# A change to a kernel

A Trainium2 kernel in raw Bass. Each change is traced through the code before it is run; then its result is given, and at the end why.

## The inputs

From the reference program:

~~~python
kernel_name = 'mk_xattn_ffn_d2_seqx_r4_5add20'
~~~

The reference program's inputs, by name, type and shape:

~~~text
x: float32 [4, 512, 256]
ctx_1024: float32 [4, 512, 256]
L0_xattn_W_diff: float32 [256, 256]
L0_xattn_b_diff: float32 [256]
L0_xattn_ln_g: float32 [256]
L0_xattn_ln_b: float32 [256]
L0_xattn_W1: float32 [1024, 256]
L0_xattn_b1: float32 [1024]
L0_xattn_W2: float32 [256, 1024]
L0_xattn_b2: float32 [256]
L0_ffn_W_in: float32 [256, 256]
L0_ffn_b_in: float32 [256]
L0_ffn_W_gate: float32 [256, 8]
L0_ffn_b_gate: float32 [8]
L0_ffn_W1: float32 [8, 256, 1024]
L0_ffn_b1: float32 [8, 1024]
L0_ffn_W2: float32 [8, 1024, 256]
L0_ffn_b2: float32 [8, 256]
L0_ffn_W_out: float32 [256, 256]
L0_ffn_b_out: float32 [256]
L1_xattn_Wq: float32 [256, 256]
L1_xattn_bq: float32 [256]
L1_xattn_Wk: float32 [256, 256]
L1_xattn_bk: float32 [256]
L1_xattn_Wv: float32 [256, 256]
L1_xattn_bv: float32 [256]
L1_xattn_Wo: float32 [256, 256]
L1_xattn_bo: float32 [256]
L1_ffn_w_red: float32 [256, 16]
L1_ffn_wg: float32 [8, 16]
L1_ffn_W1: float32 [8, 256, 512]
L1_ffn_b1: float32 [8, 512]
L1_ffn_W2: float32 [8, 512, 256]
L1_ffn_b2: float32 [8, 256]
~~~

## The kernel

This version passes the check below. Parts that the changes do not touch are left out, as marked.

~~~python
import numpy as np
import concourse.bass as bass
from concourse import mybir
from contextlib import ExitStack
from itertools import islice
F32 = mybir.dt.float32
F32R = mybir.dt.float32r
F16 = mybir.dt.float16
I32 = mybir.dt.int32
U32 = mybir.dt.uint32
ALU = mybir.AluOpType
ACT = mybir.ActivationFunctionType
AX = mybir.AxisListType
NB, TB, P, D = 4, 4, 128, 256
NT = NB * TB
S = 512
E = 8
TOK = 128
N0 = (2 * NT * P + E * (TOK - 1)) // TOK
N1 = (NT * P + E * (TOK - 1)) // TOK
H0, H1 = 1024, 512
NH, HD = 16, 16
WS = 64.0
K = 1024
# ... lines 25 to 30 stand in the diff
LATE = 0, 0, 6, 6
RP = 3
PL = 0, 0, 0, 4
LL = 0, 0, 2, 2
P_ORDER = 4, 5, 3, 0, 1, 2, 6, 7, 8, 9, 10, 11, 12, 13, 14, 15
P_SLOTS = "p0", "p1", "p2", "p3", "p4", "p5", "p6", "w1", "w3", "w4", "p7", "w2", "w5"
P_AT = {i: k for k, i in enumerate(P_ORDER)}
BANK = {i: i for i in range(8)} | {"p0": 0, "p2": 2}
class Waits:
    def __init__(self, eng):
        self.eng, self.seen = eng, {}
    def wait_ge(self, sem, value):
        if value > self.seen.get(sem.name, 0):
            self.eng.wait_ge(sem, value)
            self.seen[sem.name] = value
class Steps:
    def __init__(self, sem):
        self.sem, self.n, self.last = sem, {}, None
    def up(self, name):
        self.n[name] = self.n.get(name, 0) + 1
        self.last = (self.sem(name), self.n[name])
# ... lines 52 to 55 left out
        self.mm, self.ev, self.before = (full, use), (out, use), (out, use - 1)
class Ring:
# ... lines 58 to 64 left out
    def skip(self, n):
        self.at += n
    def ahead(self):
# ... lines 68 to 73 left out
def weave(*gens):
    gens = [g for g in gens if g is not None]
    while gens:
        for g in list(gens):
            if next(g, gens) is gens:
                gens.remove(g)
def beside(main, *sides, drain=True):
    due = [0.0] * len(sides)
    for _ in main:
        for i, (side, rate) in enumerate(sides):
            due[i] += rate
            while due[i] >= 1:
                due[i] -= 1
                next(side, None)
    for side, _ in sides:
        weave(side if drain else None)
def pause(n):
    for _ in range(n):
        yield
def chain(*gens):
    for g in gens:
        yield from g
def nothing():
    return iter(())
class Zone:
    def __init__(self, nc, start, length):
        self.nc, self.start, self.end, self.at = nc, start, start + length, start
    def __call__(self, name, *shape, dt=F32):
        t = self.nc.alloc_sbuf_tensor_at(name, list(shape), dt, offset=self.at)
# ... lines 103 to 108 left out
def build(nc, a, out):
    ctx = ExitStack()
    with ctx:
        sems = {}
        def sem(name):
            if name not in sems:
                sems[name] = ctx.enter_context(nc.semaphore("s_" + name))
            return sems[name]
        b0 = nc.sbuf_base + (-nc.sbuf_base) % 64
        PZ = Zone(nc, b0, 40 * K)
        WA = Zone(nc, PZ.end, 20 * K)
        SZ = Zone(nc, WA.end, 19 * K)
        MZ = Zone(nc, SZ.end, 128 * K)
# ... lines 122 to 184 left out
        SRS = [nc.alloc_sbuf_tensor_at(f"SRs{i}", [128, CH], F32, offset=o) for i, o in enumerate(stage)]
# ... lines 186 to 193 left out
        b2m0 = nc.alloc_sbuf_tensor_at("b2m0", [128, E * D], F32, offset=WA.start)
        SRW = [nc.alloc_sbuf_tensor_at(f"SRW{i}", [128, CH], F32, offset=WA.start + 4 * i * K) for i in range(3)]
        SRD = [nc.alloc_sbuf_tensor_at(f"SRD{i}", [128, CH], F32, offset=MZ.start + (64 + 4 * i) * K) for i in range(6, 12)]
        SRD.append(nc.alloc_sbuf_tensor_at("SRD12", [128, CH], F32, offset=FZ.start + 12 * K))
        assert FZ.start + 16 * K <= nc.sbuf_usable_end
        class Experts:
            def __init__(self, L, starts, hc, n, func, b1, b2, te, rings, rows=None):
                self.L, self.hc, self.n, self.func, self.b1, self.b2, self.te = L, hc, n, func, b1, b2, te
                n1, n2 = E * 128, E * D
                def blocks(name, n, os):
                    return [nc.alloc_sbuf_tensor_at(f"{name}{L}_{i}", [128, n], F16, offset=o) for i, o in enumerate(os)]
# ... lines 205 to 231 left out
        class Routing:
            def __init__(self, L, ns, n, small, big, te, gi, di):
# ... lines 234 to 236 left out
                self.M, self.Mc, self.ms = small(f"M{L}", 128, 4, E, dt=F16), small(f"Mc{L}", 128, E, dt=F16), small(f"ms{L}", 128, E)
# ... lines 238 to 245 left out
        GB = [nc.alloc_sbuf_tensor_at(f"GB{b}", [128, 4, 2, D], F32, offset=MZ.start + (32 + 8 * b if b < 2 else 96 + 8 * b) * K) for b in range(NB)]
# ... lines 247 to 249 left out
        AT = Zone(nc, MZ.start, 128 * K)
# ... lines 251 to 258 left out
        MT_off, QHL_off, CX_off = WA.start + 18 * K, AT.at, AT.at + 4 * K
        QHL = [AT("QHL0", 128, 2, S, dt=F32R)]
        CX = AT("CX", 128, 4, D)
        QHL.append(nc.alloc_sbuf_tensor_at("QHL1", [128, 2, S], F32R, offset=AT.at))
# ... lines 263 to 265 left out
        MTR = nc.alloc_sbuf_tensor_at("MTR", [128, S], F32R, offset=MT_off)
# ... lines 267 to 269 left out
        OS = [nc.alloc_sbuf_tensor_at(f"OS{i}", [128, S], F32, offset=o) for i, o in enumerate((Win_off, Wout_off))]
        kd = nc.dram_tensor("kd", (NB, 2, 128, 2, S), F32, kind="Internal").ap()
        qd = nc.dram_tensor("qd", (NB, 2, 128, 2, S), F32, kind="Internal").ap()
        md = nc.dram_tensor("md", (NB, NH, S), F32, kind="Internal").ap()
        vd = nc.dram_tensor("vd", (NB, 128, 4, NH, 32), F32, kind="Internal").ap()
        BZ = Zone(nc, bc_off, 5 * K)
        b1m1, wgT, wgt = BZ("b1m1", 128, 32), BZ("wgT", 16, E), BZ("wgt", E, 64)
        lgz1, top1, idxu1 = BZ("lgz1", 128, NT, E), BZ("top1", 128, NT, 8), BZ("idxu1", 128, NT, 8)
        scr = BZ("scr", 128, NT, 2)
        tei1 = [BZ(f"tei1_{i}", 1, N1) for i in range(3)]
        exz = BZ("exz", 128, NT, E)
        lng1 = [stats(BZ, f"g{i}", 4) for i in range(2)]
        HZ1 = Zone(nc, MZ.start + 16 * K, 16 * K)
        HL1 = HZ1("HL1", 128, 4, 2 * D, dt=F16)
        R1 = Routing(1, 1, N1, HZ1, HZ1, tei1, gi1, di1)
        VA_off = MZ.start + 80 * K
        SR1 = [nc.alloc_sbuf_tensor_at(f"SR1_{i}", [128, CH], F32, offset=VA_off + 4 * K * i) for i in range(2)]
        SR1 += [nc.alloc_sbuf_tensor_at(f"SR1_{i + 2}", [128, CH], F32, offset=last_zone + 4 * K * i) for i in range(4)]
        SR2 = [nc.alloc_sbuf_tensor_at(f"SR2_{i}", [128, CH], F32, offset=VA_off + 4 * K * i) for i in range(4)]
        XT1 = nc.alloc_sbuf_tensor_at("XT1", [128, 2, S], F32, offset=QHL_off)
        XR1 = nc.alloc_sbuf_tensor_at("XR1", [16, S], F32, offset=MT_off)
        EZ1 = Split2(Zone(nc, WA.start, 18 * K), Zone(nc, SZ.start, 16 * K))
        b2m1 = EZ1("b2m1", 128, E * D)
        E1 = Experts(1, [[o, o + 8 * K] for o in (MZ.start + 32 * K, MZ.start + 48 * K)] + [[MZ.start + 64 * K, last_zone]], 4, N1, ACT.Gelu, b1m1, b2m1, tei1, EZ1,
                     rows=Split2(Zone(nc, MZ.start, 16 * K), *EZ1.zones))
        PB = [ctx.enter_context(nc.psum_tensor(f"pb{i}", [128, 1024], F32)) for i in range(4)]
        bank_ap = {i: PB[i // 2][:, i % 2 * 512:i % 2 * 512 + 512] for i in range(8)}
        xv = a["x"].rearrange("b (t p) d -> b p t d", p=128)
        cv = a["ctx_1024"].rearrange("b (t p) d -> b p t d", p=128)
        ov = out.rearrange("b (t p) d -> p (b t) d", p=128)
        ring_of, uses = {}, {}
        for name, ids, total in (
                ("T", [0, 1], 8 * NB + 2), ("S", [2, 3, 4], 14 * NB), ("Y", [5, 6, 7], 23 * NB + 4),
                ("eX0", [0, 1], N0), ("eU0", [2, 3, 4], 2 * N0), ("eD0", [5, 6, 7], N0), ("cT", [4, 5], 2 * NB), ("cY", [6, 7], 4 * NB),
                ("M", [0, 1, 2, 3], (64 + 2 + 4 + 3 + 6) * NB + 7 * (NB - 1) + 1), ("S2", [4, 5, 6], 64 * NB), ("o", [7], 4 * NB), ("R", [4, 5, 6, 7], 7 + 2),
                ("eX1", [0, 1], N1), ("eU1", [2, 3, 4], N1), ("eD1", [5, 6, 7], N1)):
            ring_of[name] = ids, [uses.get(BANK[i], 0) for i in ids], total
            for k, i in enumerate(ids):
                uses[BANK[i]] = uses.get(BANK[i], 0) + (total + len(ids) - 1 - k) // len(ids)
        def ring(name):
# ... lines 310 to 363 left out
        def nop(*_):
# ... lines 365 to 367 left out
        def order(p):
            p["start"]()
            kvs = chain(*[p["kv"](b) for b in range(NB)])
            h0 = chain(p["pre"](0), p["s_exp"](0))
# ... lines 372 to 375 left out
            sp0 = p["split"]("a")
            next(sp0)
            p["loads2"]()
            beside(h0, (kvs, 1.0), drain=False)
            sp1 = p["split"]("m")
            pres = chain(*[p["moe_pre"](b) for b in range(NB - 1)])
            last = p["moe_pre"](NB - 1)
            for b in range(NB):
                if b == 2:
                    next(sp1)
                weave(chain(p["pre"](b + 1), p["s_exp"](b + 1)) if b + 1 < NB else None, p["rest"](b),
                      p["mlp"](b - 1) if b else kvs, None if b else sp0, chain(pause(LATE[b]), islice(pres, PRES[b])),
                      chain(pause(LATE[b]), islice(sp1, 16)) if b == 3 else None)
                if b == 0:
                    p["tables"]()
                if b == 1:
                    p["gate_weights"]()
            sp1 = chain(sp1, p["split"]("p"))
            m3 = p["mlp"](NB - 1)
            beside(islice(m3, 8), (pres, 1.0), drain=False)
            beside(m3, (pres, 2.0), (sp1, 2.0), drain=False)
            beside(last, (pres, 1.0), (islice(sp1, 21), 1.14), drain=False)
            p["route"](R0)
            weave(islice(sp1, 6))
            ex = p["experts"](E0)
            next(ex)
            weave(islice(sp1, 6))
            weave(islice(ex, 1))
            weave(sp1)
            weave(ex)
            p["combine_begin"]()
            mix = [p["combine"](b) for b in range(NB)]
            for g in mix:
                next(g)
            p["clear"](0)
            weave(mix[0])
            p["norms"]([0])
            beside(chain(*mix[1:]), (p["qprep"](0), QR))
            p["first_loaded"]()
            weave(p["load_v"](0))
# ... lines 416 to 440 stand in the diff
            p["route"](R1)
            ex = p["experts"](E1)
            next(ex)
            weave(down)
            weave(ex)
            p["finish"]()
        def sync_program(sync):
            w = Waits(sync)
            n = {}
            bO, M, S2, s2 = ring("o"), ring("M"), ring("S2"), []
            def load(name, o, i):
                n[name] = n.get(name, 0) + 16
                return sync.dma_start(o, i).then_inc(sem("d_" + name), 16)
            def start():
                load("x0", X[:, 0:4, :], xv[0])
                load("c", CT[:, :, :], cv[0])
# ... lines 457 to 495 left out
            def split(tag):
# ... lines 497 to 520 left out
                ahead = {"a": 2, "p": 10, "m": 3, "o": 2}.get(tag, len(ring))
# ... lines 522 to 525 left out
                for i in range(ahead):
                    fetch(i)
                yield
                for i in range(len(chunks)):
                    yield
                    if i + ahead < len(chunks):
                        fetch(i + ahead)
                    yield
            def experts(M):
                yield
                if M.L == 0:
                    yield
                    b2 = a["L0_ffn_b2"].rearrange("e d -> (e d)")
                    for half, i in ((1, 2), (0, 13)):
                        w.wait_ge(*lo_token("p", i))
                        load("b2", b2m0[:, half * CH:half * CH + CH], b2[half * CH:half * CH + CH].partition_broadcast(128))
            def combine(b):
# ... lines 543 to 548 left out
            def qprep(b):
# ... lines 550 to 565 left out
            def load_half(b, half):
                sl = slice(4 * half, 4 * half + 4)
                for c in range(2):
                    w.wait_ge(sem(f"d_kw{c}"), 16 * (b + 1))
                if b >= 2:
                    for k in s2[64 * (b - 2) + 32 * half + 29:64 * (b - 2) + 32 * half + 32]:
                        w.wait_ge(*k.ev)
                sv = kd[b].rearrange("q (j r b) c n -> j q r (b c) n", j=2, r=16)
                for j in range(2):
                    for g, x in enumerate((0, 1, 0)):
                        r0 = 64 * j + 16 * g
                        load(f"ks{b % 2}{half}", KS[b % 2][r0:r0 + 16, sl, :].bitcast(F32), sv[j, x][:, sl])
            def load_v(b):
                w.wait_ge(sem("d_vw"), 16 * (b + 1))
                if b >= 2:
                    w.wait_ge(bO.banks[0][2], bO.base[0] + 4 * (b - 1))
                load(f"va{b % 2}", VA[b % 2][:, :, :, :], vd[b])
                yield
            def clear(i):
                w.wait_ge(sem("rows"), 1)
                for j in range(2):
                    load(f"one{i}", KS[i][64 * j + 48:64 * j + 49, :, :].bitcast(F32),
                         MTR[64:65, :].bitcast(F32).unsqueeze(1).to_broadcast([1, 8, S]))
                load_half(i, 0)
# ... lines 590 to 600 stand in the diff
                            yield
                    w.wait_ge(*M.take().ev)
                    load("md", md[b][8 * half:8 * half + 8], MTR[0:8, :].bitcast(F32))
                    w.wait_ge(sem("d_md"), n["md"])
                    for j in range(2):
                        load(f"qm{b % 2}{half}", QS[b % 3][64 * j + 48:64 * j + 49, 4 * half:4 * half + 4, :].bitcast(F32),
                             md[b].rearrange("(s j) n -> j s n", j=2)[j:j + 1, 4 * half:4 * half + 4])
                    yield
            def attend_loads():
                w.wait_ge(sem("xo"), NB)
                load("we", b1m1[:, :], a["b1m1"])
                load("we", wred[:, :, :], a["wred"])
                load("we", wg8[:, :], a["L1_ffn_wg"])
            def attend(b, tails):
                def tail():
                    yield from pause(4)
                    M.skip(1)
                    yield from pause(GAP + 1)
                    for c in range(2):
                        M.take()
                        yield from pause(GAP)
                    for t in range(4):
# ... lines 623 to 633 stand in the diff
                yield from pause(GAP)
                w.wait_ge(sem("xg"), b + 1)
                load("hx", rows[:, :, D:2 * D], X[:, 4 * b:4 * b + 4, :])
                for n in (GAP, GAP, GAP + 1):
                    M.skip(1)
                    yield from pause(n)
                M.skip(1)
                yield from pause(GAP + 1)
                for _ in range(2):
                    M.skip(1)
                    yield from pause(GAP)
                w.wait_ge(sem("scr"), b + 1)
                load("hs", rows[:, :, 2 * D:2 * D + 2], scr[:, 4 * b:4 * b + 4, :])
            def attend_done():
                w.wait_ge(*lo_token("n"))
                w.wait_ge(bO.banks[0][2], bO.base[0] + 4 * NB)
                load("b2", b2m1[:, :], a["L1_ffn_b2"].rearrange("e d -> (e d)").partition_broadcast(128))
            def finish():
# ... lines 652 to 658 stand in the diff
            w = Waits(pe)
            T, Sx, Y, psum_m = ring("T"), ring("S"), ring("Y"), ring("M")
            o, cT, cY, S2, R = ring("o"), ring("cT"), ring("cY"), ring("S2"), ring("R")
            et, lt, placed_at, vw_done, wg_done = {}, {}, {}, {}, {}
            def fill(r, n):
                if n:
                    w.wait_ge(*r.ahead().before)
                    w.wait_ge(sem("idh"), 1)
                for _ in range(n):
                    pe.matmul(r.ahead().ap[:, 0:S], identh[:, :], identh[:, :].unsqueeze(1).to_broadcast([128, 4, 128]), start=True, stop=True)
            def transpose4(r, tiles):
                k = r.take()
                w.wait_ge(*k.before)
                for i, t in enumerate(tiles):
                    ins = pe.transpose(k.ap[0:t.shape[1], i * 128:(i + 1) * 128], t, ident[:, :])
                ins.then_inc(k.full, 1)
# ... lines 675 to 773 left out
            def moe_pre(b):
# ... lines 775 to 803 left out
            def tables():
# ... lines 805 to 812 left out
            def gate_weights():
# ... lines 814 to 823 left out
            def ranks(r, b, y):
# ... lines 825 to 827 left out
                w.wait_ge(sem("tables"), 1)
# ... lines 829 to 848 left out
            def route(r):
                if r is R1:
                    for x in (S2, o):
                        x.rest(w)
                y = Y if r is R0 else R
# ... lines 854 to 859 left out
                if r is R0:
# ... lines 861 to 863 left out
            def experts(M):
# ... lines 865 to 899 left out
                def down(j):
# ... lines 901 to 922 left out
                for j in range(M.n + lag):
                    ups = up(j) if j < M.n else nothing()
                    downs = down(j - lag) if j >= lag else nothing()
# ... lines 926 to 928 left out
                    weave(ups, downs)
# ... lines 930 to 938 left out
            def combine(b):
# ... lines 940 to 947 left out
                    k = cY.take()
                    w.wait_ge(*k.before)
                    for c in range(2):
                        ins = pe.matmul(k.ap[:, 0:D], MT[b % 2][:, c, t * 128:(t + 1) * 128], Wout[:, c, :], start=c == 0, stop=c == 1)
                    ins.then_inc(k.full, 1)
                    if t % 2:
                        yield
            def qprep(b):
                yield from pause(5)
                fill(psum_m, (26, 0, 0, 0)[b])
                w.wait_ge(sem("xq"), b + 1)
                for c in range(2):
                    k = transpose4(psum_m, [XQ[:, t, c * 128:(c + 1) * 128] for t in range(4)])
                    yield from pause(GAP)
                w.wait_ge(sem("d_wd"), 2 * 16)
                w.wait_ge(*k.ev)
# ... lines 964 to 970 stand in the diff
                    for t in range(4):
                        for s in range(4 * half, 4 * half + 4):
                            if (b, half, t, s) == (0, 0, 0, 2):
                                fill(o, 24)
                            ks = [psum_m.take() for _ in range(2)]
                            for k in ks:
                                w.wait_ge(*k.before)
                            for j, k in enumerate(ks):
                                pe.matmul(k.ap, QS[b % 3][64 * j:64 * j + 48, s, t * 128:(t + 1) * 128],
                                          KS[b % 2][64 * j:64 * j + 48, s, :], start=True, stop=True).then_inc(k.full, 1)
                            yield
                            yield
                    for k in ks:
                        w.wait_ge(*k.ev)
                    transpose4(psum_m, [MXB[b % 2][:, t, 8 * half:8 * half + 8] for t in range(4)])
                    yield
            def attend(b, tails):
# ... lines 988 to 1053 left out
                tails[b] = tail()
            exps = []
            def wg_norm():
# ... lines 1057 to 1060 left out
            def gate(b):
# ... lines 1062 to 1069 left out
                w.wait_ge(*k.before)
                for c in range(2):
                    ins = pe.matmul(k.ap[0:16, 0:S], wred[:, c, :], XT1[:, c, :], start=c == 0, stop=c == 1)
                ins.then_inc(k.full, 1)
                yield
                yield from pause(GAP)
                w.wait_ge(*k.ev)
                k = psum_m.take()
                w.wait_ge(*k.before)
                for t in range(4):
                    ins = pe.matmul(k.ap[:, t * E:(t + 1) * E], XR1[:, t * 128:(t + 1) * 128], wgT[:, :], start=True, stop=True)
                ins.then_inc(k.full, 1)
                yield
                yield from pause(GAP)
                ranks(R1, b, psum_m)
                yield from pause(GAP)
# ... lines 1086 to 1092 stand in the diff
            w = Waits(act)
            T, Sx, Y, psum_m = ring("T"), ring("S"), ring("Y"), ring("M")
            o, cT, S2, R = ring("o"), ring("cT"), ring("S2"), ring("R")
            def bank(x):
                return x[:, 0:S]
            def read_out(r, dst, f=ACT.Copy, view=lambda x: x, **kw):
                k = r.take()
                w.wait_ge(*k.mm)
                act.activation(dst, view(k.ap), f, **kw).then_inc(k.out, 1)
            def pre(b):
                i = b % 2
                nt, sh, at = lnx[b > 0][3], shx[b > 0], 4 * (b - 1) if b else 0
                yield from pause(2 if b else 1)
                w.wait_ge(sem("d_c"), 16 * (b + 1))
                w.wait_ge(sem("dif"), b)
                for t in range(4):
# ... lines 1109 to 1133 left out
            def rest(b):
                Y.skip(4)
                yield from pause(2 + RP)
                T.skip(2)
# ... lines 1138 to 1153 left out
            def kv(b):
# ... lines 1155 to 1164 left out
                Y.skip(4)
                yield from pause(4)
            def split(tag):
# ... lines 1168 to 1186 left out
            def moe_pre(b):
# ... lines 1188 to 1192 left out
                Y.skip(1)
# ... lines 1194 to 1201 left out
                Y.skip(1)
                yield from pause(3)
                Y.skip(1)
                yield
            def tables():
                Y.skip(1)
                read_out(T, WT[:, :, :], view=lambda x: x.rearrange("p (i n) -> p i n", i=4))
                read_out(T, BT[:, :, :], view=lambda x: x[:, 0:256].rearrange("p (i n) -> p i n", i=2))
            def route(r):
                te_at[r.L] = (Y if r is R0 else R).take().ev
                (Y if r is R0 else R).skip(1)
            def experts(M):
# ... lines 1214 to 1219 left out
                for j in range(M.n):
# ... lines 1221 to 1232 left out
                    eD.skip(1)
# ... lines 1234 to 1240 left out
            def combine(b):
# ... lines 1242 to 1252 left out
                yield from pause(2)
            def qprep(b):
                w.wait_ge(sem("ln3"), 2 if b else 1)
                w.wait_ge(sem("d_qw1"), 16 * b)
                at = 4 * (b - 1) if b else 0
                mv, nt, sh = ln3[b > 0][1], ln3[b > 0][3], shift[b > 0]
                for t in range(4):
                    ins = act.activation(XQ[:, t, :], X[:, 4 * b + t, :], ACT.Identity, scale=nt[:, at + t:at + t + 1], bias=sh[:, at + t:at + t + 1])
                ins.then_inc(sem("xq"), 1)
                yield from pause(5)
                for c in range(2):
                    read_out(psum_m, XTR[:, c, :], view=bank)
                    yield from pause(GAP)
                for c in range(2):
                    k = psum_m.take()
                    w.wait_ge(*k.mm)
# ... lines 1269 to 1275 stand in the diff
                        yield
                        yield
                    psum_m.skip(1)
                    yield
            def attend(b, tails):
                for n in range(32):
                    m = 32 * b + n
                    if m >= len(EX):
                        w.wait_ge(*av_token(m - len(EX)))
                    for i in range(2):
                        k = S2.take()
                        w.wait_ge(*k.mm)
                        act.activation(EX[m % len(EX)][:, i, :], k.ap, ACT.Exp, scale=0.25).then_inc(k.out, 1)
                    yield
                    if n in (10, 18, 26):
                        read_out(o, OS[(n - 10) // 8 % 2][:, :])
                    if n in (12, 20, 28):
                        psum_m.skip(1)
                    yield
                def tail():
                    r = R if b == NB - 1 else psum_m
                    yield
                    read_out(o, OS[1][:, :])
                    yield from pause(3)
                    r.skip(1)
                    yield from pause(GAP + 1)
                    for c in range(2):
                        if c and b == NB - 1:
                            r.skip(1)
                        else:
                            read_out(r, XTR[:, c, :], view=bank)
                        yield from pause(GAP)
                    for t in range(4):
                        r.skip(1)
                        yield from pause(2)
                tails[b] = tail()
            def gate(b):
                yield from pause(GAP)
                w.wait_ge(sem("d_qw0"), 16 * NB)
                w.wait_ge(sem("d_md"), 16 * 2 * NB)
                for c in range(2):
                    read_out(psum_m, XT1[:, c, :], view=bank)
                    yield from pause(GAP)
                k = psum_m.take()
                w.wait_ge(sem("xg"), b + 1)
                w.wait_ge(sem("d_hl1"), 16 * b)
                act.activation(HL1[:, :, 0:D], XQ[:, :, :], ACT.Copy).then_inc(sem("x_hi1"), 1)
                yield
                w.wait_ge(*k.mm)
                act.activation(XR1[:, :], k.ap[0:16, 0:S], ACT.Copy).then_inc(k.out, 1)
                yield from pause(GAP)
                psum_m.skip(1)
                yield
                w.wait_ge(sem("exz"), b + 1)
                z = exz[:, 4 * b:4 * b + 4, :]
                act.activation(z, z, ACT.Exp).then_inc(sem("ez"), 1)
                yield from pause(GAP)
                for _ in range(2):
# ... lines 1334 to 1340 stand in the diff
            w, c = Waits(v), Steps(sem)
            T, Sx, Y, psum_m = ring("T"), ring("S"), ring("Y"), ring("M")
            cY, R = ring("cY"), ring("R")
            def rsqrt(x, n, tmp, parts=128):
                y, i1, t1, hv = (tmp[0:parts, k * n:(k + 1) * n] for k in range(4))
                w.wait_ge(*c.last)
                v.tensor_single_scalar(i1.bitcast(I32), x.bitcast(I32), 1, ALU.logical_shift_right).then_inc(*c.up("v"))
                v.tensor_scalar(hv, x, -0.5, None, ALU.mult, ALU.bypass)
                w.wait_ge(*c.last)
                v.tensor_scalar(y.bitcast(I32), i1.bitcast(I32), -1.0, float(0x5f3759df), ALU.mult, ALU.add).then_inc(*c.up("v"))
                for _ in range(3):
                    w.wait_ge(*c.last)
                    v.tensor_tensor(t1, y, hv, ALU.mult).then_inc(*c.up("v"))
                    w.wait_ge(*c.last)
                    v.tensor_tensor(t1, t1, y, ALU.mult).then_inc(*c.up("v"))
                    w.wait_ge(*c.last)
# ... lines 1357 to 1509 left out
            def kv(b):
# ... lines 1511 to 1518 left out
                Y.skip(4)
# ... lines 1520 to 1528 left out
            def split(tag):
# ... lines 1530 to 1538 left out
            def moe_pre(b):
# ... lines 1540 to 1545 left out
                T.skip(2)
# ... lines 1547 to 1574 left out
            def gate_weights():
# ... lines 1576 to 1581 left out
            def tables():
                k = Y.take()
                pi, sh, lo = (prow[:, i:i + 1] for i in range(3))
                T.skip(2)
# ... lines 1586 to 1607 left out
                v.tensor_scalar(qmask[:, 1, :], io8[:, :], qe, None, ALU.is_le, ALU.bypass).then_inc(*c.up("tables"))
# ... lines 1609 to 1623 left out
            def place(r, b, y):
# ... lines 1625 to 1645 left out
                w.wait_ge(sem("tables"), 1)
# ... lines 1647 to 1665 left out
                else:
                    v.tensor_reduce(r.ms[:, :], r.M[:, :, :].rearrange("p t e -> p e t"), AX.X, ALU.add).then_inc(*c.up("v"))
                    w.wait_ge(*c.last)
                    v.tensor_tensor(r.Mc[:, :], r.Mc[:, :], r.ms[:, :], ALU.add).then_inc(*c.up("v"))
# ... lines 1670 to 1678 left out
            def route(r):
# ... lines 1680 to 1711 left out
            def experts(M):
# ... lines 1713 to 1728 left out
                def down(j):
# ... lines 1730 to 1762 left out
                for j in range(M.n + lag):
# ... lines 1764 to 1767 left out
                    if j >= lag:
                        down(j - lag)
# ... lines 1770 to 1773 left out
            def combine_begin():
                all_out(w, E0)
                v.memset(MTR[64:65, :].bitcast(F32), 1.0).then_inc(*c.up("rows"))
            def combine(b):
# ... lines 1778 to 1794 left out
            x2_done, x3_done, placed_at, wg_done = {}, {}, {}, {}
            def norms(bs):
                ts = [4 * b + t for b in bs for t in range(4)]
                of, sh = ln3[bs[0] > 0], shift[bs[0] > 0]
                sc = ln_stats([X[:, t, :] for t in ts], of, [x2_done[t] for t in ts])
                for i, (m, r) in enumerate(sc):
                    ins = v.scalar_tensor_tensor(out=sh[:, i:i + 1], in0=m, scalar=-1.0, in1=r, op0=ALU.mult, op1=ALU.mult)
                ins.then_inc(*c.up("ln3"))
            def qprep(b):
                yield from pause(5)
                for cc in range(2):
                    psum_m.take()
                    yield from pause(GAP)
                for cc in range(2):
                    k = psum_m.take()
                    w.wait_ge(sem("q_hi"), 2 * b + cc + 1)
                    w.wait_ge(sem(f"d_qw{cc}"), 16 * b)
# ... lines 1812 to 1818 stand in the diff
                        for s in range(4 * half, 4 * half + 4):
                            for j in range(2):
                                k = psum_m.take()
                                w.wait_ge(*k.mm)
                                v.tensor_reduce(mx[:, t, 2 * s + j:2 * s + j + 1], k.ap, AX.X, ALU.max).then_inc(k.out, 1)
                            yield
                            yield
                    k = psum_m.take()
                    w.wait_ge(*k.mm)
                    w.wait_ge(sem("d_md"), 16 * (2 * b + half))
                    v.tensor_scalar(MTR[0:8, :], k.ap[0:8, 0:S], -1.0, None, ALU.mult, ALU.bypass).then_inc(k.out, 1)
                    yield
            def attend(b, tails):
                cxv = CX[:, :, :].rearrange("p a n -> p (a n)").rearrange("p (t h d) -> p t h d", t=4, h=NH)
                def norm(g, r):
                    k, rc = r.take(), RC[g % 2]
# ... lines 1835 to 1864 left out
                tails[b] = tail()
            def wg_norm():
# ... lines 1867 to 1884 left out
            def gate(b):
# ... lines 1886 to 1906 left out
                w.wait_ge(*c.last)
                bt = slice(4 * b, 4 * b + 4)
                v.tensor_tensor(exz[:, bt, :], lgz1[:, bt, :], top1[:, bt, 0:1].to_broadcast([128, 4, E]), ALU.subtract).then_inc(*c.up("exz"))
                for t in range(4 * b, 4 * b + 4):
                    ins = v.max_index(idxu1[:, t, :].bitcast(U32), top1[:, t, :], lgz1[:, t, :])
                ins.then_inc(*c.up("v"))
                onehot(R1, idxu1[:, 4 * b:4 * b + 4, :])
                w.wait_ge(sem("ez"), b + 1)
                v.tensor_reduce(scr[:, bt, 0], exz[:, bt, :], AX.X, ALU.add).then_inc(*c.up("v"))
                w.wait_ge(*c.last)
                v.reciprocal(scr[:, bt, 0], scr[:, bt, 0]).then_inc(*c.up("scr"))
                yield from pause(GAP)
                place(R1, b, psum_m)
                yield from pause(GAP)
                if b < NB - 1:
                    placed(R1, b, psum_m)
# ... lines 1923 to 1929 stand in the diff
            w = Waits(pool)
            Sx, Y = ring("S"), ring("Y")
            vw_done = {}
            def pre(b):
                yield from pause(14)
                q, x = Q[b % 3], X[:, 4 * b:4 * b + 4, :]
                w.wait_ge(sem("d_wp"), 7 * 16)
                w.wait_ge(sem("tanh"), b + 1)
                w.wait_ge(sem("q"), b + 1)
                w.wait_ge(*vw_done[b])
                pool.tensor_tensor(q[:, :, :], q[:, :, :], VW[b][:, :, 0:D], ALU.add).then_inc(sem("qv"), 1)
                w.wait_ge(sem("qv"), b + 1)
                pool.tensor_tensor(q[:, :, :], q[:, :, :], bdiff.unsqueeze(1).to_broadcast([128, 4, D]), ALU.add).then_inc(sem("qb"), 1)
                pool.tensor_tensor(x, x, lnb.unsqueeze(1).to_broadcast([128, 4, D]), ALU.add).then_inc(sem("xb"), 1)
                if b:
                    add_b2(b - 1)
# ... lines 1946 to 1954 left out
            def rest(b):
                Y.skip(4)
# ... lines 1957 to 1960 left out
            def mlp(b):
                for hc in range(8):
                    Sx.skip(1)
                    yield
                for _ in range(4):
                    Y.skip(1)
# ... lines 1967 to 1984 left out
            def moe_pre(b):
                yield from pause(MP + 2)
                Y.skip(1)
                yield
                for _ in range(2):
                    Y.skip(2)
# ... lines 1991 to 1995 left out
                Y.skip(1)
                yield from pause(3)
                Y.skip(1)
                yield
            def experts(M):
# ... lines 2001 to 2022 left out
                ahead = (4, 6)[L]
                for j in range(ahead):
# ... lines 2025 to 2027 left out
                for j in range(M.n):
                    if j + ahead < M.n:
                        fetch(j + ahead)
# ... lines 2031 to 2037 left out
            def qprep(b):
# ... lines 2039 to 2047 left out
                    w.wait_ge(*av_token(31))
                if b == 0:
                    return
                sv = qd[b].rearrange("q (j r b) c n -> j q r (b c) n", j=2, r=16)
                for j in range(2):
                    for g, x in enumerate((0, 0, 1)):
                        r0 = 64 * j + 16 * g
                        pool.dma_start(QS[b % 3][r0:r0 + 16, :, :].bitcast(F32), sv[j, x]).then_inc(sem(f"d_qs{b % 2}"), 16)
            def attend(b, tails):
                tails[b] = pause(24)
                yield from pause(64)
            def gate(b):
                yield from pause(3 * GAP)
                w.wait_ge(sem("x_hi1"), b + 1)
                pool.tensor_tensor(HL1[:, :, D:2 * D], XQ[:, :, :], HL1[:, :, 0:D], ALU.subtract).then_inc(sem("x_lo1"), 1)
                w.wait_ge(sem("x_lo1"), b + 1)
                pool.dma_start(E1.rows[b * S:b * S + S, 0:D].rearrange("(t p) d -> p t d", p=128), HL1[:, :, :].bitcast(F32)).then_inc(sem("d_hl1"), 16)
# ... lines 2065 to 2072 stand in the diff
        block.gpsimd(pool_program)
        block.scalar(scalar_program)
        block.vector(vector_program)
        block.tensor(tensor_program)
def layouts(v):
    f = np.float32
    c = np.ascontiguousarray
    def kmaj(w, k):
        return c(w.reshape(k, 128, w.shape[-1]).transpose(1, 0, 2))
    def heads(w):
        return w.reshape(-1, 4, 2, 2, 16).transpose(0, 2, 3, 4, 1).reshape(w.shape)
    d = {}
    for n in ("x", "ctx_1024", "L0_xattn_ln_g", "L0_xattn_ln_b", "L0_xattn_b_diff", "L0_xattn_b2", "L0_ffn_b_out",
              "L1_xattn_bo", "L1_xattn_bv", "L0_ffn_b_in", "L0_ffn_b_gate"):
        d[n] = c(v[n])
    d["ident"] = np.eye(128, dtype=f)
# ... lines 2089 to 2128 left out
~~~

## The check

Each version is built for the chip and then run in the instruction-level simulator with its race detector on. The run must end, and the outputs must be finite and agree with the reference within bounds. A version can fail by a data race, a semaphore race, a deadlock, NaN or inf, wrong values, a read of memory that it has not written, or a refusal by the build. The simulator fills memory that was never written with NaN and refuses most reads of bytes that still belong to an earlier tile. The race detector takes semaphore waits and drains, with what follows from them, as order. Queue order serves between TensorE's matmuls and transposes, except in the row-tile case below; on another engine it does not order a compute instruction's write after an earlier compute instruction's read, whatever the distance. It also counts as data races, when nothing orders them, two engines on one PSUM bank and 32-partition quadrant, reads included; two matmuls from different row tiles of one tiling mode into one bank and quadrant; and two Pool instructions in which different Q7 cores both read or both write the same 16 partitions, the cores being counted from each operand's start partition. A wait on an engine's compute instruction covers its earlier compute instructions. Most reads of SBUF or PSUM bytes last written under another tensor's name are refused, padding included.

## Change 1, to the kernel above

~~~diff
--- before.py
+++ after.py
@@ -25,6 +25,7 @@
 CH = 1024
 GAP, MP, QR = 3, 5, 3
 LAG = 1, 2
+LEAD = 48
 REGS = 6
 XR = 4, 8
 PRES = 0, 0, 13, 13
@@ -416,25 +417,24 @@
             p["clear"](1)
             weave(p["load_v"](1))
             p["norms"]([1, 2, 3])
-            m0 = p["maxima"](0)
-            beside(islice(m0, 40), (p["qprep"](1), 1.0))
+            ms = chain(*[p["maxima"](b) for b in range(NB)])
+            beside(islice(ms, LEAD), (p["qprep"](1), 1.0))
             p["attend_loads"]()
             def gates(bs):
                 for b in bs:
                     yield from p["gate"](b)
             tails, down = {}, p["split"]("o")
             for b in range(NB):
-                if 1 <= b < NB - 1:
-                    p["load_half"](b + 1, 1)
                 last = b + 1 == NB
                 if last:
                     p["wg_norm"]()
-                beside(p["attend"](b, tails),
-                       (chain(tails[b - 1] if b else nothing(), p["load_v"](b + 1) if 1 <= b < NB - 1 else nothing(),
-                              p["qprep"](b + 2) if b + 2 < NB else nothing(),
-                              chain(p["split"]("n"), islice(down, 1), pause(6), islice(down, 4), pause(4), islice(down, 4)) if last else nothing()), 1.0 if b else 1.3),
-                       (gates(range(NB - 1)) if last else chain(nothing() if b else m0, p["maxima"](b + 1, b + 2 if b + 2 < NB else None)),
-                        1.1 if b else 1.6))
+                side = chain(tails[b - 1] if b else nothing(), p["load_v"](b + 1) if 1 <= b < NB - 1 else nothing(),
+                             p["qprep"](b + 2) if b + 2 < NB else nothing(),
+                             chain(p["split"]("n"), islice(down, 1), pause(6), islice(down, 4), pause(4), islice(down, 4)) if last else nothing())
+                early = gates(range(NB - 1)) if last else nothing()
+                beside(p["attend"](b, tails), (ms, 66 / 64), (side, 1.0), (early, 1.1), drain=False)
+                weave(side)
+                weave(early)
             p["attend_done"]()
             weave(islice(tails[NB - 1], 8))
             beside(chain(tails[NB - 1], gates([NB - 1])), (down, 0.3), drain=False)
@@ -590,11 +590,9 @@
                 load_half(i, 1)
             def first_loaded():
                 w.wait_ge(*q_loaded(0))
-            def maxima(b, ahead=None):
+            def maxima(b):
                 for half in range(2):
                     for t in range(4):
-                        if ahead is not None and (half, t) == (1, 3):
-                            load_half(ahead, 0)
                         for _ in range(4):
                             M.skip(2)
                             yield
@@ -623,11 +621,15 @@
                         M.take()
                         yield from pause(2)
                 for n in range(32):
+                    if n == 16 and b + 2 < NB:
+                        load_half(b + 2, 0)
                     s2.extend([S2.take(), S2.take()])
                     yield
                     if n in (12, 20, 28):
                         M.skip(1)
                     yield
+                if b + 2 < NB:
+                    load_half(b + 2, 1)
                 tails[b] = tail() if b < NB - 1 else pause(24)
             def gate(b):
                 rows = E1.rows[b * S:b * S + S].rearrange("(t p) d -> p t d", p=128)
@@ -652,7 +654,7 @@
                 all_out(w, E1)
             order(dict(start=start, kv_load=kv_load, loads1=loads1, loads2=loads2, pre=pre, s_exp=lambda b: pause(4), rest=lambda b: pause(3 + RP),
                        mlp=lambda b: pause(13), kv=kv, split=split, moe_pre=lambda b: pause(MP + 9), tables=nop, gate_weights=nop,
-                       route=nop, experts=experts, combine_begin=nop, combine=combine, first_loaded=first_loaded, clear=clear, norms=nop, qprep=qprep, load_half=load_half,
+                       route=nop, experts=experts, combine_begin=nop, combine=combine, first_loaded=first_loaded, clear=clear, norms=nop, qprep=qprep,
                        load_v=load_v, maxima=maxima, attend_loads=attend_loads, attend=attend, wg_norm=lambda: M.skip(1), gate=gate,
                        attend_done=attend_done, finish=finish))
         def tensor_program(pe):
@@ -964,7 +966,7 @@
                 for c in range(2):
                     project(psum_m, XTR, 0, c)
                     yield from pause(GAP)
-            def maxima(b, ahead=None):
+            def maxima(b):
                 for half in range(2):
                     w.wait_ge(*q_loaded(b))
                     w.wait_ge(sem(f"d_ks{b % 2}{half}"), 96 * (b // 2 + 1))
@@ -1086,7 +1088,7 @@
                 place(R1, b, psum_m)
                 yield from pause(GAP)
             order(dict(start=nop, kv_load=nop, loads1=nop, loads2=nop, pre=pre, s_exp=s_exp, rest=rest, mlp=mlp, kv=kv, split=skip_split,
-                       moe_pre=moe_pre, tables=tables, gate_weights=gate_weights, route=route, experts=experts, combine_begin=nop, combine=combine, first_loaded=nop, clear=nop, norms=nop, qprep=qprep, load_half=nop,
+                       moe_pre=moe_pre, tables=tables, gate_weights=gate_weights, route=route, experts=experts, combine_begin=nop, combine=combine, first_loaded=nop, clear=nop, norms=nop, qprep=qprep,
                        load_v=lambda b: pause(1), maxima=maxima, attend_loads=nop, attend=attend, wg_norm=wg_norm, gate=gate,
                        attend_done=nop, finish=nop))
         def scalar_program(act):
@@ -1269,7 +1271,7 @@
                     w.wait_ge(sem(f"d_qw{c}"), 16 * b)
                     act.activation(QHL[c][:, 0, :], k.ap[:, 0:S], ACT.Identity, bias=pp[:, 12 + c:13 + c]).then_inc(sem("q_hi"), 1)
                     yield from pause(GAP)
-            def maxima(b, ahead=None):
+            def maxima(b):
                 for half in range(2):
                     for _ in range(16):
                         psum_m.skip(2)
@@ -1334,7 +1336,7 @@
                     psum_m.skip(1)
                     yield from pause(GAP)
             order(dict(start=nop, kv_load=nop, loads1=nop, loads2=nop, pre=pre, s_exp=s_exp, rest=rest, mlp=mlp, kv=kv, split=split,
-                       moe_pre=moe_pre, tables=tables, gate_weights=lambda: Y.skip(1), route=route, experts=experts, combine_begin=nop, combine=combine, first_loaded=nop, clear=nop, norms=nop, qprep=qprep, load_half=nop,
+                       moe_pre=moe_pre, tables=tables, gate_weights=lambda: Y.skip(1), route=route, experts=experts, combine_begin=nop, combine=combine, first_loaded=nop, clear=nop, norms=nop, qprep=qprep,
                        load_v=lambda b: pause(1), maxima=maxima, attend_loads=nop, attend=attend, wg_norm=lambda: psum_m.skip(1), gate=gate,
                        attend_done=nop, finish=nop))
         def vector_program(v):
@@ -1812,7 +1814,7 @@
                     v.scalar_tensor_tensor(out=QHL[cc][:, 1, :], in0=k.ap[:, 0:S], scalar=pp[:, 12 + cc:13 + cc], in1=QHL[cc][:, 0, :].bitcast(F32),
                                            op0=ALU.add, op1=ALU.subtract).then_inc(k.out, 1)
                     yield from pause(GAP)
-            def maxima(b, ahead=None):
+            def maxima(b):
                 mx = MXB[b % 2]
                 for half in range(2):
                     for t in range(4):
@@ -1923,7 +1925,7 @@
                 yield from pause(GAP)
             order(dict(start=start, kv_load=nop, loads1=nop, loads2=nop, pre=pre, s_exp=s_exp, rest=rest, mlp=mlp, kv=kv, split=split,
                        moe_pre=moe_pre, tables=tables, gate_weights=gate_weights, route=route, experts=experts,
-                       combine_begin=combine_begin, combine=combine, first_loaded=nop, clear=nop, norms=norms, qprep=qprep, load_half=nop,
+                       combine_begin=combine_begin, combine=combine, first_loaded=nop, clear=nop, norms=norms, qprep=qprep,
                        load_v=lambda b: pause(1), maxima=maxima, attend_loads=nop, attend=attend, wg_norm=wg_norm, gate=gate,
                        attend_done=nop, finish=nop))
         def pool_program(pool):
@@ -2065,8 +2067,8 @@
                 yield from pause(4 * GAP + 2)
             order(dict(start=nop, kv_load=nop, loads1=nop, loads2=nop, pre=pre, s_exp=s_exp, rest=rest, mlp=mlp, kv=kv, split=skip_split,
                        moe_pre=moe_pre, tables=lambda: Y.skip(1), gate_weights=lambda: Y.skip(1), route=lambda r: Y.skip(2) if r is R0 else None, experts=experts,
-                       combine_begin=nop, combine=lambda b: pause(6), first_loaded=nop, clear=nop, norms=nop, qprep=qprep, load_half=nop,
-                       load_v=lambda b: pause(1), maxima=lambda b, ahead=None: pause(66), attend_loads=nop, attend=attend, wg_norm=nop, gate=gate,
+                       combine_begin=nop, combine=lambda b: pause(6), first_loaded=nop, clear=nop, norms=nop, qprep=qprep,
+                       load_v=lambda b: pause(1), maxima=lambda b: pause(66), attend_loads=nop, attend=attend, wg_norm=nop, gate=gate,
                        attend_done=nop, finish=nop))
         block = ctx.enter_context(nc.Block())
         block.sync(sync_program)
~~~

### Trace

1. Hunks in order.
 - `LEAD = 48` is added as a constant.
 - `order`: `m0` and the per-block `maxima(b + 1, ...)` become one chain `ms` over four blocks. 48 steps run ahead, then `ms` runs at 66/64 per `attend` step. The side list becomes (ms, side, early) with `drain=False`, followed by `weave(side)` and `weave(early)`. The `load_half` call goes. This touches the order of ring M (PSUM banks 0 to 3), S2 (banks 4 to 6) and all waits in these generators.
 - Sync `maxima` loses `load_half(ahead, 0)`.
 - Sync `attend` gains `load_half(b + 2, 0)` at n == 16 and `load_half(b + 2, 1)` after the loop. These touch `KS[b % 2]`, `s2` and `d_ks*`.
 - The `order(dict(...))` calls lose `load_half`; the `maxima` signatures lose `ahead`. Pool keeps `pause(66)`.

2. Length of `maxima`. The tensor version has per half 4 x 4 pairs with two yields each, plus one after `transpose4`: 33, so 66 in all. Vector has the same. Scalar has 16 x 2 + 1 per half, 66. Pool has 66. `attend` on sync, scalar and Pool is 64 yields. 64 x 66/64 is exactly 66 calls. At the start of `attend(b)` the chain stands at 48 + 66b, which is step 48 of block b. For b = 3 it stands at 246 of 264, so 18 steps of `maxima(3)` remain.

3. Is `maxima(b)` half 0 ready before `attend(b)`? Half 0 ends at step 33, before 48. Half 1 ends at step 66, which is 18 calls into `attend(b)`, before n = 16 at step 33. The order of head halves holds.

4. Can the moved KS loads overwrite live keys? For b = 0, n = 16, `s2` holds 32 entries, and `load_half(2, 0)` waits on `s2[29:32]`. Those S2 products come after `maxima(0)` half 0 in TensorE order, and the Trainium skill's TensorE page says matmuls complete in program order. After the loop `s2` holds 64 entries and half 1 waits on 61..63, while `maxima(0)` half 1 ended near step 18. For b = 1, `load_half(3, 0)` waits on 93..95, which exist at n = 16 (96 entries). Blocks 2 and 3 load nothing. The reader waits `96 * (b // 2 + 1)`, six DMAs of 16 per load. `maxima(2)` begins in `attend(1)` at call 19, after both loads of block 2 were issued in `attend(0)`. This suspicion closes at `for k in s2[...]: w.wait_ge(*k.ev)`.

5. Is ring M still counted alike? All printed engines use two M entries per pair and one per half in the same segments, and all take the same (ms, side, early) order. The number of entries is unchanged. Pool does not hold ring M, so its `pause(24)` against 22 does not shift a bank.

6. Which other stage shares bytes with `maxima`? `XR1` sits at `MT_off`, as `MTR` does, and `XT1` sits at `QHL_off` with `QHL0`. `gate` writes XT1 and XR1. Scalar `gate` guards this with `w.wait_ge(sem("d_qw0"), 16 * NB)` and `w.wait_ge(sem("d_md"), 16 * 2 * NB)`. A race on MTR is therefore held off by the second wait, but that wait demands 128.

7. Who supplies 128? Sync issues one `load("md", ...)` of 16 per half of each `maxima`. Four blocks of two halves make 8 x 16 = 128. The last 16 come from `maxima(3)` half 1, after `w.wait_ge(*M.take().ev)` on the token of its final transpose. In the old order `maxima(3)` was drained inside `attend(2)`, so the value was on its way before any gate. In the new order that last transpose is the 18th `ms` call inside `attend(3)`, at main step 18 (18 x 66/64 = 18.56, 17 x 66/64 = 17.53).

8. When does scalar meet the wait? In `attend(3)`, `early = gates(range(NB - 1))` runs at 1.1. The due sums are 1.1, 1.2, 1.3 and 1.4, giving one call in each of main steps 1 to 4. `yield from pause(GAP)` uses three calls, so the fourth reaches the `d_md` wait at main step 4. Scalar has then issued its exponentials for n = 0 and 1, which is four S2 tokens (0..3). Its queue stops there, because the wait is an instruction in its own stream.

9. Can TensorE reach main step 18 without scalar? Through ring M: the two transposes that gate(0) sends to `read_out(psum_m, XT1[:, c, :], view=bank)` are M tokens, and scalar frees them only after the `d_md` wait. Matching ring order puts scalar's takes at early calls 4 and 7, so the first lies no later than main step 4. Between there and step 18 `maxima(3)` still takes about seven pairs, roughly 14 M tokens on four banks. Each does `for k in ks: w.wait_ge(*k.before)`, so within four tokens TensorE needs the bank that scalar has not emptied. TensorE stops before the last transpose.

10. Could the body of tensor `attend` or the head of tensor `gate`, both left out, avoid this? Step 9 rests on the shared ring positions: scalar, sync, vector and tensor must agree on token order, and scalar's position is printed. A second cycle runs on S2. Three banks with tokens 0..3 freed allow issue only through token 6, while n = 8 at main step 18 calls for tokens up to 17 if the tensor part of `attend` keeps the printed pace. That body is not shown, so this is support and not the base.

11. The cycle is: scalar waits `d_md` >= 128; sync waits for the final maxima transpose to be evacuated; vector waits for that transpose; TensorE waits on an M bank whose release is scalar's XT1 copy, behind the `d_md` wait. At most 7 x 16 = 112 can be present. No timing alters this, since every link is program order or a semaphore wait.

12. Remaining places. `MXB[b % 2]` is reused two blocks later, after vector waited for the transpose that read it. `MTR[0:8]` is protected by `d_md` >= 16(2b + half). `QS[3 % 3]` is refilled behind `av_token(31)` in partly omitted lines and keeps its place in `side`. `load_v` still follows `tails[b - 1]` in its chain. No earlier fault appears in blocks 0 to 2.

13. Weighing: the added KS loads are ordered, and the MTR/XR1 alias is protected by a wait that is now placed ahead of its own supplier. The circular wait at the start of `attend(3)` holds on every schedule and is the first fault found. The forecast is a deadlock.

Verdict before the run: it deadlocks (chance of passing: 4 in 100).

### Result

The version deadlocked.

~~~text
DeadlockException: Deadlock detected!
simulate(): machine quiescent with 44 timeline(s) still parked — deadlock:
  core 0 I-1153: parked on SemWait { wait: SyncWait { sync_type: semaphore, id: 206, ant_name: Some("s_x_hi1"), wait_mode: sem_ge_imm, wait_value: Some(1), wait_reg: None }, receive_overhead_ns: 35 }
  core 0 I-18759: parked on SemWait { wait: SyncWait { sync_type: semaphore, id: 127, ant_name: Some("s_ev_5"), wait_mode: sem_ge_imm, wait_value: Some(115), wait_reg: None }, receive_overhead_ns: 29 }
  core 0 I-4654: parked on SemWait { wait: SyncWait { sync_type: semaphore, id: 172, ant_name: Some("s_d_md"), wait_mode: sem_ge_imm, wait_value: Some(128), wait_reg: None }, receive_overhead_ns: 4 }
[cut]
~~~

## Trying a fix

Steps 7 and 8 found it: I-4654 is scalar's `d_md` wait for 128. I-18759 (`s_ev_5`, 115) fits step 10's S2 cycle: bank 5's base is 49, so use 116 is token 199, block 3's token 7. I-1153 (`s_x_hi1`, 1) is Pool behind scalar.

~~~diff
--- before.py
+++ after.py
@@ -432,5 +432,5 @@
                              p["qprep"](b + 2) if b + 2 < NB else nothing(),
                              chain(p["split"]("n"), islice(down, 1), pause(6), islice(down, 4), pause(4), islice(down, 4)) if last else nothing())
-                early = gates(range(NB - 1)) if last else nothing()
+                early = chain(pause(18), gates(range(NB - 1))) if last else nothing()
                 beside(p["attend"](b, tails), (ms, 66 / 64), (side, 1.0), (early, 1.1), drain=False)
                 weave(side)
~~~

Early call 22 now meets the `d_md` wait at main step 20, after the 18th `ms` call at step 18, so the supplier precedes the wait on every engine. Each gate has 23 calls: 87 early calls against 70 leave 17 to `weave(early)`, before `attend_done`. Ring counts stay. Left-out split or staging lines may still hide a race or a dependence on the gates' old place; the run ended too early to exclude that. Chance of passing: 80 in 100.

The patched version passed the check.

The pass confirms that the cycle is gone and that the left-out split and staging lines hide no second fault that the check finds in this order; the patched version was not run on a chip. `pause(18)` cures the deadlock by putting the wait behind its supplier. It gives up the gates' overlap with the first 17 main steps of `attend(3)`, while the `ms` chain stays. A `LEAD` of 66 would finish `maxima(3)` inside `attend(2)`, untested.

## Why change 1 failed

A semaphore wait in an engine's stream needs a supplier that does not depend on work queued behind that wait. The rule follows from program order in each engine's stream. Before the change, `maxima(3)` was drained inside `attend(2)`, ahead of every gate, and the wait served to guard `XR1`, which shares `MT_off` with `MTR`. A chip would hang too, since every link is program order or a semaphore wait; TensorE's link stands in left-out lines, and I-18759 is the evidence for it.

The trace in hindsight. The forecast was right, and steps 7 and 8 decided it.

Step 9 is false in "about seven pairs, roughly 14 M tokens". After `ms` call 4 of `attend(3)`, pairs remain at calls 6, 8, 10, 12, 14 and 16, so six pairs and 12 tokens. The conclusion stands, since 12 still exceeds four banks.

Step 11 names "an M bank" as TensorE's stop. The message points to an S2 bank instead, which is likely the second cycle, the one that step 10 called "support and not the base". Steps 9 and 10 both rested on left-out TensorE lines. The pass of the patched version, which moves only the gates, bears out their place ahead of the end of `maxima(3)` as the fault; it does not tell which of the two cycles would have stopped TensorE alone.

To carry over. When a reordering lets one stage overlap another that used to be drained first, recount every semaphore total the later stage waits for. Check that its last supplier does not need work queued behind that wait, above all where the wait only guards shared bytes.
